# A change to a kernel

A Trainium2 kernel in raw Bass. Each change is traced through the code before it is run; then its result is given, and at the end why.

## The inputs

From the reference program:

~~~python
kernel_name = 'mk_adaln_d1_jaxref_r8_41a9a2'
_drawn_inputs = setup_inputs
def setup_inputs(seed: int=0):
    np.random.seed(seed)
    _w = jnp.asarray
    def _L0_attn_setup():
        import jax, jax.numpy as jnp
        import numpy as np
        NUM_HEADS = 16
        key = jax.random.key(seed)
        k1, k2, k3 = jax.random.split(key, 3)
        B, S, H = (2, 256, 256)
        x = jax.random.normal(k1, (B, S, H), dtype=jnp.float32)
        lim_qkv = (6.0 / (H + 3 * H)) ** 0.5
        lim_out = (6.0 / (H + H)) ** 0.5
        Wqkv = jax.random.uniform(k2, (3 * H, H), jnp.float32, -lim_qkv, lim_qkv)
        bqkv = jnp.zeros((3 * H,), jnp.float32)
        Wout = jax.random.uniform(k3, (H, H), jnp.float32, -lim_out, lim_out)
        bout = jnp.zeros((H,), jnp.float32)
        return {'x': x, 'Wqkv': Wqkv, 'bqkv': bqkv, 'Wout': Wout, 'bout': bout}
    _L0_attn_in = _L0_attn_setup()
    def _L0_ffn_setup():
        import jax, jax.numpy as jnp
        import numpy as np
        E, H, I = (8, 256, 512)
        TOP_K = 1
        B, S = (1, 256)
        key = jax.random.key(seed)
        ks = jax.random.split(key, 7)
        std = 0.02
        return {'hidden_states': jax.random.normal(ks[0], (B, S, H), dtype=jnp.float32), 'router_w': jax.random.normal(ks[1], (E, H), dtype=jnp.float32) * std, 'gate_up_proj': jax.random.normal(ks[2], (E, H, 2 * I), dtype=jnp.float32) * std, 'down_proj': jax.random.normal(ks[3], (E, I, H), dtype=jnp.float32) * std, 'shared_gate_w': jax.random.normal(ks[4], (H, I), dtype=jnp.float32) * std, 'shared_up_w': jax.random.normal(ks[5], (H, I), dtype=jnp.float32) * std, 'shared_down_w': jax.random.normal(ks[6], (I, H), dtype=jnp.float32) * std}
    _L0_ffn_in = _L0_ffn_setup()
    _L0_c = _w((lambda *s: np.random.randn(*s).astype(np.float32) * 0.05)(4, 256))
    _L0_wmod = _w((lambda *s: np.random.randn(*s).astype(np.float32) * 0.05)(256, 6 * 256) * 256 ** (-0.5))
    _d = {'L0_attn_x': _L0_attn_in['x'], 'L0_attn_Wqkv': _L0_attn_in['Wqkv'], 'L0_attn_bqkv': _L0_attn_in['bqkv'], 'L0_attn_Wout': _L0_attn_in['Wout'], 'L0_attn_bout': _L0_attn_in['bout'], 'L0_ffn_router_w': _L0_ffn_in['router_w'], 'L0_ffn_gate_up_proj': _L0_ffn_in['gate_up_proj'], 'L0_ffn_down_proj': _L0_ffn_in['down_proj'], 'L0_ffn_shared_gate_w': _L0_ffn_in['shared_gate_w'], 'L0_ffn_shared_up_w': _L0_ffn_in['shared_up_w'], 'L0_ffn_shared_down_w': _L0_ffn_in['shared_down_w'], 'L0_c': _L0_c, 'L0_wmod': _L0_wmod}
    _x0 = _d['L0_attn_x']
    _d['L0_attn_x'] = jax.random.normal(jax.random.fold_in(jax.random.key(seed), 1), (4, 512, 256), dtype=_x0.dtype)
    del _x0
    return _d
def setup_inputs(seed=0):
    import zlib
    import numpy as np
    out = dict(_drawn_inputs(seed))
    spreads = {'L0_attn_bqkv': (0.0, 0.309), 'L0_attn_bout': (0.0, 0.332)}
    factors = {'L0_ffn_router_w': 8.0,
     'L0_ffn_gate_up_proj': 8.0,
     'L0_ffn_down_proj': 8.0,
     'L0_ffn_shared_gate_w': 8.0,
     'L0_ffn_shared_up_w': 8.0,
     'L0_ffn_shared_down_w': 8.0}
    for name, (base, spread) in spreads.items():
        noise = np.random.default_rng([zlib.crc32(name.encode()), seed]).standard_normal(out[name].shape)
        drawn = base * np.exp(spread * noise) if base else spread * noise
        out[name] = jnp.asarray(drawn.astype(out[name].dtype))
    for name, factor in factors.items():
        out[name] = (out[name] * factor).astype(out[name].dtype)
    return out
~~~

## The kernel

This version passes the check below. Parts that the changes do not touch are left out, as marked.

~~~python
import numpy as np
import concourse.bass as bass
from concourse import mybir
from contextlib import ExitStack
F32, F16, BF16, I32 = mybir.dt.float32, mybir.dt.float16, mybir.dt.bfloat16, mybir.dt.int32
U32 = mybir.dt.uint32
ALU = mybir.AluOpType
ACT = mybir.ActivationFunctionType
AX = mybir.AxisListType
P = 128
B, S, H = 4, 512, 256
NH, HD = 16, 16
E, I = 8, 512
TT = S // P
NT = B * TT
KC = H // P
FC = I // P
RT = NT + E - 1
WS = 64.0
EPS = 1e-5
WE = KC * 2 * I + FC * H
WX = 2 * WE
ROW = 520
OOB = 1 << 20
NEG = -1e30
UNITS = 11
BU = 4 * UNITS
CUM = [4, 8, 10, 11]
STEP = 1024
GR = 4
YR = 4
NEAR = 3
GAP = 10240
SPLIT_AT = 5
DEEP = 1
POOL_UNITS = (9, 11, 13, 15)
NG = 4
def group_heads(g):
    return g % 2, 4 * (g // 2)
def place(e):
    return (E - e) * WX + (GAP if E - e >= NEAR else 0)
def query_units():
    return [(0, 0, 4), (1, 0, 2), (1, 2, 2)] + [(t, i, 1) for t in (2, 3) for i in range(4)]
def key_units():
    return [(0, i, 1) for i in range(4)] + [(1, i, 1) for i in range(4)] + [(2, 0, 2), (2, 2, 2), (3, 0, 4)]
SIDE = [(1, "max", 0, 1), (4, "v", 1, 0), (5, "stats1", 2, 0), (6, "v", 1, 1),
# ... lines 47 to 53 left out
LAST = [(3, "up", 0, 0), (7, "hidden", 0, 0), (8, "up", 0, 1), (12, "hidden", 0, 1), (13, "up", 0, 2),
        (17, "hidden", 0, 2), (18, "up", 0, 3), (24, "hidden", 0, 3), (28, "down", 0, 0),
        (31, "down", 0, 1)]
def side_jobs(b, n):
    early = 6 if b < 0 else 0
    jobs = [(job, b + d, part) for at, job, d, part in SIDE
            if at - (min(early, at - 2) if d == 2 else 0) == n and 0 <= b + d < B]
    if b == B - 1:
        jobs += [(job, c, part) for at, job, c, part in LAST if at == n]
    return jobs
def build(nc, x, wqkvT, bqkv, bqkc, woutT, bout, rwT, gup, down, sgw, suw, sdw, cT, wmod, out):
    ctx = ExitStack()
    with ctx:
        def sb(name, shape, dt=F32):
            return ctx.enter_context(nc.sbuf_tensor(name, shape, dt))
        def sem(name):
            return ctx.enter_context(nc.semaphore(name))
        qk_d = nc.dram_tensor("qk_d", [2, 2, NH, 3, HD, S], F16).ap()
        ng_d = nc.dram_tensor("ng_d", [2, 2, 2, 32, P], F16).ap()
        mod_d = nc.dram_tensor("mod_d", [B, 4 * H], F32).ap()
        gb_d = nc.dram_tensor("gb_d", [B, H], F32).ap()
        xs_d = nc.dram_tensor("xs_d", [RT * P, ROW // 2], U32).ap()
        W = sb("W", [P, (E + 1) * WX + GAP], F16)
# ... lines 77 to 94 left out
        ij_i = sb("ij_i", [P, NT], I32)
        it_i = sb("it_i", [P, RT], I32)
        iw = sb("iw", [P, E])
        ij = sb("ij", [P, NT])
        it = sb("it", [P, RT])
        cs = sb("cs", [P, 2, KC, B])
        sac = sb("sac", [P, KC, B])
# ... lines 102 to 130 left out
        pos_i = sb("pos_i", [P, NT], I32)
        tec = sb("tec", [P, RT, E])
        tef = sb("tef", [P, RT])
        te_i = sb("te_i", [P, RT], I32)
        teg = sb("teg", [P, RT])
        srow = sb("srow", [P, NT])
        fillb = sb("fillb", [P, ROW], F16)
        fill = fillb[:, :]
        at = [0]
        def early(cols, dt=F32):
            n = cols * (2 if dt == F32 else 1)
            v = W[:, at[0]:at[0] + n]
            at[0] += n
            return v.bitcast(F32) if dt == F32 else v
# ... lines 145 to 165 left out
        PT = [probs[:, pt_at[j]:pt_at[j] + 4 * (S - P * j)].rearrange("p (i n) -> p i n", i=4)
# ... lines 167 to 179 left out
        gbr = [h2T[:, n // 2, n % 2, S:2 * S].bitcast(F32) for n in range(GR)]
        ry = [h2T[:, n // 2, n % 2, 2 * S:3 * S].bitcast(F32) for n in range(YR)]
        rhT = hT.rearrange("p s f n -> p (s f n)").rearrange("p (r s f n) -> p r s f n", r=4, s=2, f=FC)[:, 0:2]
        bank = [ctx.enter_context(nc.psum_tensor(f"bank{i}", [P, 512], F32)) for i in range(8)]
        S0, S1, T0, T1, T2, OTb, M0, M1 = bank
        SB = [S0, S1, T2]
        def t_bank(N):
            return [T0, T1][N % 2] if N < BU * (B - 1) else [T0, T1, T2][N % 3]
# ... lines 188 to 250 left out
        s_r = sem("s_r")
        s_lg = sem("s_lg")
        s_dv = sem("s_dv")
        s_po = sem("s_po")
        s_eld = [sem(f"s_eld{r}") for r in range(4)]
        s_eh = sem("s_eh")
        s_el = sem("s_el")
        s_elp = sem("s_elp")
        s_g = sem("s_g")
        s_u = sem("s_u")
        s_silu = sem("s_silu")
        s_hid = sem("s_hid")
        s_hh = sem("s_hh")
        s_hl = sem("s_hl")
        s_y = sem("s_y")
        s_ye = sem("s_ye")
        s_x3 = sem("s_x3")
        s_out = sem("s_out")
        s_fill = sem("s_fill")
        s_oh = sem("s_oh")
        s_rank = sem("s_rank")
        s_pos = sem("s_pos")
        s_te = sem("s_te")
        s_top = sem("s_top")
        s_sg = sem("s_sg")
        s_srow = sem("s_srow")
        s_sct = sem("s_sct")
        s_ld = [sem(f"s_ld{r}") for r in range(NT)]
        s_gbr = [sem(f"s_gbr{r}") for r in range(GR)]
        s_rxt = sem("s_rxt")
        s_rxe = sem("s_rxe")
        s_rg = sem("s_rg")
        s_ru = sem("s_ru")
        s_rsilu = sem("s_rsilu")
        s_rhid = sem("s_rhid")
        s_rht = sem("s_rht")
        s_rhh = sem("s_rhh")
        s_rhl = sem("s_rhl")
        s_ry = sem("s_ry")
        s_rye = sem("s_rye")
        s_add = sem("s_add")
        QU, KU = query_units(), key_units()
        def side_bank(job, c, k):
            tail = {"attn": [T0, T1], "out": [T2, OTb], "h2": [T0, T1], "route": [T2]}
            head = {"turn": [M1, M0], "qk": [M1, M0, S0, S1]}
            if c == 0 and job in head:
                return head[job][k]
            return tail[job][k] if c == B - 1 and job in tail else M1
        def released(job, c, k):
            return {"down": (s_ye, TT * c + 2 * (k + 1)),
                    "max": (s_neg, 2 * c + k + 1), "v": (s_v, TT * c + 2 * (k + 1)),
                    "attn": (s_atl, KC * c + k + 1), "turn": (s_h32, KC * c + k + 1),
                    "out": (s_x2, TT * c + 2 * (k + 1)), "qk": (s_q32, 4 * c + k + 1),
                    "h2": ((s_hta, s_htd)[k % 2], c + 1), "route": (s_lg, c + 1)}[job]
        unit_list = [(E - i, u) for i in (0, 1, 2, 3, 4, 8, 5, 6, 7) for u in range(3)]
        def split_done(n):
            by_pool = n in POOL_UNITS
            return (s_elp if by_pool else s_el,
                    sum((m in POOL_UNITS) == by_pool for m in range(n + 1)))
        def slot(n):
            return n % 3 if n < 12 else (n - 12) % 4
        def staged(n):
            if slot(n) < 3:
                return stage[:, slot(n), :].rearrange("p (s n) -> p s n", s=4)
            return h2T[:, :, :, 0:S].bitcast(F32).rearrange("p a k n -> p (a k) n")
        def loaded_count(n):
            return 32 * sum(slot(m) == slot(n) for m in range(n + 1))
        def weights(n, part):
            e, u = unit_list[n]
            c = place(e) + STEP * u + part * WE
            return W[:, c:c + STEP].rearrange("p (s n) -> p s n", s=4)
        def up_banks(n):
            return (S0, S1) if n < FC * DEEP or n % 2 == 0 else (M0, M1)
        NU = len(unit_list)
        def early_splits(b, gr):
            if b == B - 2:
                return range(gr, gr + 1) if gr < 3 else range(0)
            if b == B - 1:
                return range(3 + 2 * gr, 5 + 2 * gr) if gr < 3 else range(0)
            return range(0)
        def ffn_splits(n):
            return (2, 1, 1, 1, 1, 1, 2, 2, 2, 2, 2, 1)[n - FC * DEEP]
# ... lines 333 to 336 left out
        def _(sp):
# ... lines 338 to 351 left out
            def qk_out(b, f):
                r = b % 2
                for a, j, part in ((0, 0, 0), (0, 2, 0), (1, 0, 2), (1, 1, 2), (0, 1, 1), (1, 2, 3)):
                    if (a, j) == (0, 0):
                        sp.wait_ge(s_qh, 4 * b + 2 * (f + 1))
                    if (a, j) == (0, 1):
                        sp.wait_ge(s_ql, 4 * b + 2 * (f + 1))
                    sp.dma_start(qk_d[r, a, 8 * f:8 * f + 8, j], qk16[:, part, f]).then_inc(s_qkw[r][f], 16)
# ... lines 360 to 374 left out
            def mod_rows(b):
                r = b % 2
                if b >= 2:
                    sp.wait_ge(s_rl, TT * (b - 1))
                sp.dma_start(bc[:, r, :], mod_d[b, 0:3 * H].partition_broadcast(P)).then_inc(s_bc[r], 16)
            def maxima_out(b, f):
                sp.wait_ge(s_neg, 2 * b + f + 1)
                sp.dma_start(ng_d[b % 2, f].rearrange("s p q -> p s q"), negm[:, :, :]).then_inc(s_ngw, 16)
            def maxima(b, f):
                r = b % 2
                sp.wait_ge(s_ngw, 16 * (2 * b + f + 1))
                src = ng_d[r, f].rearrange("s (two i t) q -> two s i (t q)", two=2, i=4)
                for par in range(2):
                    sp.dma_start(qs[r][P - 2:P, 4 * f:4 * f + 4, par], src[par]).then_inc(s_ng[r][f], 16)
# ... lines 389 to 413 left out
            for b in range(-1, B):
# ... lines 415 to 417 left out
                if 0 <= b < B - 1:
                    if b == 0:
                        sp.wait_ge(s_const, 5)
                    tiles = slice(8 * b, min(RT, 8 * (b + 1)))
                    sp.dma_start(xs_d.rearrange("(n p) w -> p n w", p=P)[:, tiles],
                                 fill.bitcast(U32).unsqueeze(1).to_broadcast([P, tiles.stop - tiles.start, ROW // 2])
# ... lines 424 to 426 left out
                    loaded += 1
                if b < 0:
                    qk_out(1, 0)
                    stacks(1, 0)
                if b + 1 < B:
                    maxima_out(b + 1, 0)
                    maxima(b + 1, 0)
                if 2 <= b + 2 < B:
                    qk_out(b + 2, 0)
                    stacks(b + 2, 0)
                if b + 2 < B:
                    qk_out(b + 2, 1)
                if 0 < b + 1 < B:
                    mod_rows(b + 1)
                if b + 2 < B:
                    stacks(b + 2, 1)
                if b < 0:
                    sp.wait_ge(s_m4, 1)
                    sp.dma_start(mod_d[:, :], m4[:, :]).then_inc(s_md, 16)
                    sp.dma_start(gb_d[:, :], m4[:, 3 * H:4 * H]).then_inc(s_md, 16)
                    sp.wait_ge(s_md, 32)
                    mod_rows(0)
                    sp.dma_start(gbb[:, :, :], mod_d[:, 3 * H:4 * H].partition_broadcast(P)).then_inc(s_gbb, 16)
            def result(b):
                sp.wait_ge(s_x3, TT * (b + 1))
                sp.dma_start(out[b].rearrange("(t p) n -> p t n", p=P),
                             x_sb[:, TT * b:TT * (b + 1), :]).then_inc(s_out, 16)
            for b in range(DEEP):
                result(b)
            for n in range(loaded, NU):
                expert_load(n)
            sp.wait_ge(s_sct, 16 * NT)
            for r in range(NT):
                sp.dma_start(row[:, r, :].bitcast(U32), xs_d[P * r:P * (r + 1), :]).then_inc(s_ld[r], 16)
            for b in range(DEEP, B):
                result(b)
            for r in range(NT, RT):
                q = r - NT
                sp.wait_ge(s_rhid, q + 1)
                sp.wait_ge(s_rxt, q + 1)
                sp.wait_ge(s_add, 16 * (q + 1))
                sp.dma_start(row[:, q, :].bitcast(U32), xs_d[P * r:P * (r + 1), :]).then_inc(s_ld[q], 16)
        @block.gpsimd
        def _(po):
            g = nc.gpsimd
            n_po = [0]
            def link(ins):
                n_po[0] += 1
                ins.then_inc(s_po, 1)
                po.wait_ge(s_po, n_po[0])
            link(g.memset(ident[:, :], 0.0))
            link(g.affine_select(out=ident[:, :], in_=ident[:, :], compare_op=ALU.not_equal, fill=1.0,
                                 base=0, pattern=[[-1, P]], channel_multiplier=1))
            g.tensor_copy(ident16[:, :], ident[:, :])
            g.memset(neghalf[:, :], -0.5).then_inc(s_const, 1)
            po.wait_ge(s_const, 1)
            def constants():
                link(g.tensor_copy(identb[:, :], ident[:, :]))
                link(g.memset(maskb[:, :], 0.0))
                g.affine_select(out=maskb[:, :], in_=maskb[:, :], compare_op=ALU.is_ge, fill=NEG,
                                base=0, pattern=[[-1, P]], channel_multiplier=1).then_inc(s_const, 1)
                po.wait_ge(s_const, 2)
                link(g.memset(v1[0], 1.0))
                g.memset(v1[1], 1.0).then_inc(s_const, 1)
                po.wait_ge(s_const, 3)
                g.memset(qs[1].rearrange("p h two n -> p (h two n)").bitcast(F32), 0.0).then_inc(s_const, 1)
                po.wait_ge(s_const, 4)
                link(g.memset(fill, 0.0))
                g.memset(fill[:, 514:516].bitcast(I32), OOB).then_inc(s_const, 1)
                g.memset(ones16[:, :], 1.0)
                g.memset(onesE[:, :], 1.0)
                link(g.memset(tri16[:, :], 1.0))
                g.affine_select(out=tri16[:, :], in_=tri16[:, :], compare_op=ALU.is_ge, fill=0.0,
                                base=-1, pattern=[[1, P]], channel_multiplier=-1)
                g.iota(iw_i[:, :], pattern=[[-1, E]], base=E, channel_multiplier=0)
                g.iota(ij_i[:, :], pattern=[[P, NT]], base=0, channel_multiplier=0)
                link(g.iota(it_i[:, :], pattern=[[1, RT]], base=0, channel_multiplier=0))
                g.tensor_copy(iw[:, :], iw_i[:, :])
                g.tensor_copy(ij[:, :], ij_i[:, :])
                g.tensor_copy(it[:, :], it_i[:, :])
                g.iota(row32[:, :, 257].bitcast(I32), pattern=[[P, NT]], base=0, channel_multiplier=1)
                g.iota(row32[:, :, 258].bitcast(I32), pattern=[[1, B], [0, TT]], base=0, channel_multiplier=0)
                link(g.memset(row32[:, :, 259], 0.0))
            def rstd(ve, mv, rs, b, ready, done):
                c = slice(TT * b, TT * (b + 1))
                po.wait_ge(ready, b + 1)
                link(g.tensor_scalar(ve[:, c], mv[:, c, 1], EPS, 0.0, ALU.add, ALU.add))
                g.tensor_tensor(rs[:, c], ve[:, c], neghalf[:, :], ALU.pow).then_inc(done, 1)
            def modulation_rows(part):
                if part == 0:
                    po.wait_ge(s_mr, 2)
                    g.tensor_copy(m4[:, H:2 * H], mraw[:, H:2 * H])
                    g.tensor_scalar(m4[:, 2 * H:3 * H], mraw[:, 2 * H:3 * H], 1.0, 0.0, ALU.add, ALU.add)
                gate = slice(3 * H * part, 3 * H * part + H)
                sign, size = m4t[:, 0:H], m4t[:, H:2 * H]
                link(g.tensor_scalar(sign, mraw[:, gate], 0.0, 2.0, ALU.is_ge, ALU.mult))
                link(g.tensor_scalar(sign, sign, -1.0, 0.0, ALU.add, ALU.add))
                link(g.tensor_tensor(size, mraw[:, gate], sign, ALU.mult))
                link(g.tensor_scalar(size, size, 0.25, 0.0, ALU.max, ALU.add))
                i = g.tensor_tensor(m4[:, gate], sign, size, ALU.mult)
                if part == 0:
                    link(i)
                else:
                    i.then_inc(s_m4, 1)
                    po.wait_ge(s_m4, 1)
            def h_low(b, k):
                po.wait_ge(s_h32, KC * b + k + 1)
                if b and k == 0:
                    po.wait_ge(s_qkv, 6 * b)
                g.tensor_tensor(h1[:, 1, k], h32[:, k], h1[:, 0, k], ALU.subtract).then_inc(s_h1l, 1)
            def qk_low(b, u):
                po.wait_ge(s_q32, 4 * b + u + 1)
                if b and u % 2 == 0:
                    po.wait_ge(s_qkw[(b - 1) % 2][u // 2], 16 * 6 * ((b - 1) // 2 + 1))
                g.tensor_tensor(qk16[:, 2 * (u % 2) + 1, u // 2], q32[:, u % 2],
                                qk16[:, 2 * (u % 2), u // 2], ALU.subtract).then_inc(s_ql, 1)
            def bias_x(b):
                po.wait_ge(s_bc[b % 2], 16 * (b // 2 + 1))
                po.wait_ge(s_xn, TT * (b + 1))
                if b == 0:
                    po.wait_ge(s_bias, 48)
                link(g.tensor_tensor(bga, boutb, bc[:, b % 2, 0:H], ALU.mult))
                for t in range(TT):
                    i = g.tensor_tensor(x_sb[:, TT * b + t], x_sb[:, TT * b + t], bga, ALU.add)
                link(i)
                g.tensor_copy(ve1[0:1, 0:1], ve1[0:1, 0:1]).then_inc(s_xb, 1)
            def mask(G, j):
                po.wait_ge(s_exp, UNITS * G + CUM[j])
                d = PT[j][:, :, 0:P]
                g.affine_select(out=d, in_=d, compare_op=ALU.is_ge, fill=0.0, base=0,
                                pattern=[[0, 4], [1, P]], channel_multiplier=-1).then_inc(s_msk, 1)
            def modulate2(b, t):
                po.wait_ge(s_hm, TT * b + t + 1 - (2 if b == B - 1 else 0))
                link(g.tensor_tensor(h2f[:, t], h2f[:, t], bc[:, b % 2, 2 * H:3 * H], ALU.mult))
                g.tensor_tensor(h2f[:, t], h2f[:, t], bc[:, b % 2, H:2 * H], ALU.add).then_inc(s_h2, 1)
            def split_low(n):
                po.wait_ge(s_eh, n + 1)
                link(g.tensor_scalar(staged(n), staged(n), WS, 0.0, ALU.mult, ALU.add))
                g.tensor_tensor(weights(n, 1), staged(n), weights(n, 0), ALU.subtract).then_inc(s_elp, 1)
            rstd(ve1, mv1, rs1, 0, s_mv, s_rstd)
# ... lines 567 to 583 left out
                            rstd(ve1, mv1, rs1, c, s_mv, s_rstd)
                        elif job == "turn":
                            h_low(c, k)
                        elif job == "qk":
                            qk_low(c, k)
                        elif job == "stats2":
                            rstd(ve2, mv2, rs2, c, s_mv2, s_rstd2)
                        elif job == "scale2":
                            modulate2(c, k)
                        elif job == "bias":
                            bias_x(c)
            split_low(9)
            rstd(ve2, mv2, rs2, B - 1, s_mv2, s_rstd2)
            for t in (2, 3):
                modulate2(B - 1, t)
            for n in (11, 13, 15):
                split_low(n)
            po.wait_ge(s_pos, 1)
            po.wait_ge(s_srow, 1)
            po.wait_ge(s_fill, 16 * (B - 1))
            for n in range(NT):
                g.indirect_dma_start(xs_d, bass.IndirectOffsetOnAxis(ap=pos_i[:, n:n + 1].bitcast(U32), axis=0),
                                     row[:, n, :].bitcast(U32), None).then_inc(s_sct, 16)
            def gate_rows(r):
                po.wait_ge(s_ld[r % NT], 16 * (r // NT + 1))
                if r == 0:
                    po.wait_ge(s_u, FC * B)
                if r >= GR:
                    po.wait_ge(s_rye, r - GR + 1)
                g.indirect_dma_start(gbr[r % GR], None, gb_d,
                                     bass.IndirectOffsetOnAxis(ap=row32[:, r % NT, 258:259].bitcast(U32), axis=0)
                                     ).then_inc(s_gbr[r % GR], 16)
            for r in range(4):
                gate_rows(r)
            po.wait_ge(s_out, 16 * B)
            for r in range(RT):
                po.wait_ge(s_rye, r + 1)
                g.indirect_dma_start(out.rearrange("b s n -> (b s) n"),
                                     bass.IndirectOffsetOnAxis(ap=row32[:, r % NT, 257:258].bitcast(U32), axis=0),
                                     ry[r % YR], None, bounds_check=B * S - 1, oob_is_err=False,
                                     compute_op=ALU.add).then_inc(s_add, 16)
                if r + 4 < RT:
                    gate_rows(r + 4)
                po.wait_ge(s_add, 16 * (r + 1))
        @block.scalar
        def _(ac):
            a = nc.scalar
            ac.wait_ge(s_c, 16)
            a.activation(cs[:, 1], cs[:, 0], ACT.Silu).then_inc(s_sc, 1)
            ac.wait_ge(s_wq, 16)
            a.activation(wq16[:, 0], wq_s, ACT.Copy, scale=WS).then_inc(s_wh, 1)
            def other_high():
                ac.wait_ge(s_wo, 32)
                a.activation(wo16[:, 0], wo_s, ACT.Copy, scale=WS).then_inc(s_wh, 1)
                a.activation(rw16[:, 0], rw_s[:, :, :], ACT.Copy, scale=WS).then_inc(s_wh, 1)
            def h_parts(b, k):
                ac.wait_ge(s_xt, KC * b + k + 1)
                if b == 0 and k == 0:
                    ac.wait_ge(s_col, 1)
                if b and k == 0:
                    ac.wait_ge(s_qkv, 6 * b)
                    ac.wait_ge(s_ql, 4 * b)
                for dst, s in ((h1[:, 0, k], s_h1h), (h32[:, k], s_h32)):
                    a.activation(dst, side_bank("turn", b, k)[:, :], ACT.Identity, bias=sac[:, k, b:b + 1],
                                 scale=cac[:, k, b:b + 1]).then_inc(s, 1)
            def qk_parts(b, u):
                ac.wait_ge(s_qkv, 6 * b + u + 1)
                if b and u % 2 == 0:
                    ac.wait_ge(s_qkw[(b - 1) % 2][u // 2], 16 * 6 * ((b - 1) // 2 + 1))
                if u >= 2:
                    ac.wait_ge(s_ql, 4 * b + u - 1)
                else:
                    ac.wait_ge(s_h1l, KC * (b + 1))
                isk = u % 2
                for dst, s in ((qk16[:, 2 * isk, u // 2], s_qh), (q32[:, u % 2], s_q32)):
                    a.activation(dst, side_bank("qk", b, u)[:, :], ACT.Identity,
                                 bias=bqk[:, 2 * isk + u // 2:2 * isk + u // 2 + 1],
                                 scale=1.0 / WS if isk else 0.25 / WS).then_inc(s, 1)
            def exps(N):
                G, n = N // UNITS, N % UNITS
                j, i, m = KU[n]
                w = S - P * j
                ac.wait_ge(s_st, N + 1)
                if i == 0 and G:
                    ac.wait_ge(s_pv, 4 * (G - 1) + j + 1)
                a.activation(PT[j][:, i:i + m, :],
                             t_bank(N)[:, 0:m * w].rearrange("p (i n) -> p i n", i=m),
                             ACT.Exp).then_inc(s_exp, 1)
            def outs(G):
                ac.wait_ge(s_pv, 4 * G + 4)
                if G >= 2:
                    ac.wait_ge(s_rt, G - 1)
                a.activation(OTs[:, G % 2], OTb[:, :], ACT.Copy).then_inc(s_ote, 1)
            def attn_high(b, k):
                ac.wait_ge(s_at, KC * b + k + 1)
                if b and k == 0:
                    ac.wait_ge(s_o, TT * b)
                a.activation(aT[:, 0, k], side_bank("attn", b, k)[:, :], ACT.Copy).then_inc(s_ath, 1)
            def rows_high(b, t):
                n = TT * b + t
                if b == B - 1 and t < 2:
                    ac.wait_ge(s_h2v, t + 1)
                elif b == B - 1:
                    ac.wait_ge(s_h2, n - 1)
                else:
                    ac.wait_ge(s_h2, n + 1)
                a.activation(row[:, n, 0:H], h2f[:, t], ACT.Copy).then_inc(s_rh, 1)
            def h2_high(b):
                ac.wait_ge(s_ht, 2 * b + 1)
                a.activation(h2T[:, 0, :, S * b:S * (b + 1)],
                             side_bank("h2", b, 0)[:, :].bitcast(F16).rearrange("p (k n) -> p k n", k=KC),
                             ACT.Copy).then_inc(s_hta, 1)
# ... lines 696 to 710 left out
            def silu(n):
                ac.wait_ge(s_g, n + 1)
                if n == 0:
                    ac.wait_ge(s_pv, 16 * (B - 1))
                if n >= 2:
                    ac.wait_ge(s_hid, n - 1)
                deep = n < FC * DEEP
                a.activation(g32[:, n % 2], up_banks(n)[0][:, :], ACT.Tanh if deep else ACT.Silu,
                             scale=0.5 / WS if deep else 1.0 / WS).then_inc(s_silu, 1)
            def hidden_high(n):
                ac.wait_ge(s_hid, n + 1)
                if n >= FC and n % FC == 0:
                    ac.wait_ge(s_y, TT * (n // FC))
                a.activation(hT[:, 0, n % FC], hid[:, n % 2], ACT.Copy).then_inc(s_hh, 1)
# ... lines 725 to 733 left out
            for b in range(-1, B):
                for n in range(BU):
                    G = NG * b + n // UNITS
# ... lines 737 to 779 left out
            def routed_high(r):
                ac.wait_ge(s_rht, r + 1)
                if r >= 2:
                    ac.wait_ge(s_ry, r - 1)
                a.activation(rhT[:, r % 2, 0].rearrange("p f n -> p (f n)"), T1[:, :],
                             ACT.Copy).then_inc(s_rhh, 1)
            for r in range(RT + 1):
                if r:
                    routed_high(r - 1)
                if r < RT:
                    ac.wait_ge(s_rg, r + 1)
                    if r >= 2:
# ... lines 792 to 795 left out
        def _(ve):
            v = nc.vector
            n_dv = [0]
            def link(ins):
                n_dv[0] += 1
                ins.then_inc(s_dv, 1)
                ve.wait_ge(s_dv, n_dv[0])
            def stats1(b):
                ve.wait_ge(s_x[b], 16)
                for t in range(TT):
                    i = v.bn_stats(st1[:, TT * b + t], x_sb[:, TT * b + t])
                link(i)
                for t in range(TT):
                    i = v.bn_aggr(mv1[:, TT * b + t], st1[:, TT * b + t])
                i.then_inc(s_mv, 1)
            def norm1(b):
                ve.wait_ge(s_rstd, b + 1)
                ve.wait_ge(s_mv, b + 1)
                if b:
                    ve.wait_ge(s_xt, KC * b)
                for t in range(TT):
                    n = TT * b + t
                    v.tensor_scalar(xn[:, t], x_sb[:, n], mv1[:, n, 0:1], rs1[:, n:n + 1],
                                    ALU.subtract, ALU.mult).then_inc(s_xn, 1)
            def v_out(b, k):
                ve.wait_ge(s_qkv, 6 * b + 5 + k)
                if k == 0 and b == 0:
                    ve.wait_ge(s_const, 3)
                if k == 0 and b >= 2:
                    ve.wait_ge(s_pv, 16 * (b - 1))
                for t in (2 * k, 2 * k + 1):
                    dst = v1[b % 2][:, NH * 17 * t:NH * 17 * (t + 1)].rearrange("p (h d) -> p h d", d=17)
                    src = M1[:, H * (t % 2):H * (t % 2 + 1)].rearrange("p (h d) -> p h d", d=HD)
                    v.scalar_tensor_tensor(dst[:, :, 0:HD], src, 1.0 / WS,
                                           bvb.rearrange("p (h d) -> p h d", d=HD),
                                           ALU.mult, ALU.add).then_inc(s_v, 1)
            def modulation_columns():
                ve.wait_ge(s_mc, 1)
                ve.wait_ge(s_bias, 48)
                v.tensor_copy(sac[:, :, :], T2[:, 0:8].rearrange("p (k b) -> p k b", k=KC))
                v.tensor_scalar(cac[:, :, :], T2[:, 8:16].rearrange("p (k b) -> p k b", k=KC),
                                1.0, None, ALU.add)
                v.tensor_scalar(bqk[:, 0:2], bqk[:, 0:2], 0.25, None, ALU.mult).then_inc(s_col, 1)
            def low_qkv():
                ve.wait_ge(s_wh, 1)
                v.scalar_tensor_tensor(wq16[:, 1], wq_s, WS, wq16[:, 0], ALU.mult,
                                       ALU.subtract).then_inc(s_wl, 1)
            def low_others():
                ve.wait_ge(s_wh, 3)
                v.scalar_tensor_tensor(wo16[:, 1], wo_s, WS, wo16[:, 0], ALU.mult, ALU.subtract)
                v.scalar_tensor_tensor(rw16[:, 1], rw_s[:, :, :], WS, rw16[:, 0], ALU.mult,
                                       ALU.subtract).then_inc(s_wl, 1)
            def maxima(N):
                b, gr = N // BU, N % BU // UNITS
                t, i, m = QU[N % UNITS]
                w = P * (t + 1)
                par, hp0 = group_heads(gr)
                ve.wait_ge(s_s1, N + 1)
                if N % BU == 0 and b >= 2:
                    ve.wait_ge(s_mt, 2 * (b - 1))
                v.tensor_reduce(mx_v[:, b % 2, hp0 // 4, par, i:i + m, t],
                                SB[N % 3][:, 0:m * w].rearrange("p (i n) -> p i n", i=m),
                                AX.X, ALU.max).then_inc(s_mx, 1)
            def negate(b, f):
                ve.wait_ge(s_mt, 2 * b + f + 1)
                if b or f:
                    ve.wait_ge(s_ngw, 16 * (2 * b + f))
                link(v.tensor_scalar(negm[:, 0], M1[0:32, 0:P], -1.0, None, ALU.mult))
                v.scalar_tensor_tensor(negm[:, 1], M1[0:32, 0:P], -1.0, negm[:, 0], ALU.mult,
                                       ALU.subtract).then_inc(s_neg, 1)
            def normalise(G):
                b, gr = G // NG, G % NG
                ve.wait_ge(s_rt, G + 1)
                if b and gr == 0:
                    ve.wait_ge(s_at, KC * b)
                src = M0[:, :].rearrange("p (t i d) -> p t i d", t=TT, i=4)
                r = rec[:, G % 2, :].rearrange("p (t i) -> p t i", t=TT)
                link(v.reciprocal(r, src[:, :, :, HD]))
                par, hp0 = group_heads(gr)
                dst = an.rearrange("p t (h two d) -> p two t h d", two=2, d=HD)[:, par, :, hp0:hp0 + 4]
                v.tensor_tensor(dst, src[:, :, :, 0:HD], r.unsqueeze(3).to_broadcast([P, TT, 4, HD]),
                                ALU.mult).then_inc(s_nrm, 1)
            def attn_low(b, k):
                ve.wait_ge(s_ath, KC * b + k + 1)
                if b and k == 0:
                    ve.wait_ge(s_o, TT * b)
                v.tensor_tensor(aT[:, 1, k], side_bank("attn", b, k)[:, :], aT[:, 0, k],
                                ALU.subtract).then_inc(s_atl, 1)
            def residual(b, k):
                for t in (2 * k, 2 * k + 1):
                    n = TT * b + t
                    if t % 2 == 0:
                        ve.wait_ge(s_o, n + 2)
                    if t == 0:
                        ve.wait_ge(s_xb, b + 1)
                        if b:
                            ve.wait_ge(s_rl, TT * b)
                    link(v.scalar_tensor_tensor(o1[:, t], side_bank("out", b, k)[:, H * (t % 2):H * (t % 2 + 1)],
                                                1.0 / WS, bc[:, b % 2, 0:H], ALU.mult, ALU.mult))
                    v.tensor_tensor(x_sb[:, n], x_sb[:, n], o1[:, t], ALU.add).then_inc(s_x2, 1)
            def stats2(b):
                ve.wait_ge(s_x2, TT * (b + 1))
                for t in range(TT):
                    i = v.bn_stats(st2[:, TT * b + t], x_sb[:, TT * b + t])
                link(i)
                for t in range(TT):
                    i = v.bn_aggr(mv2[:, TT * b + t], st2[:, TT * b + t])
                i.then_inc(s_mv2, 1)
            def scale2(b, t):
                n = TT * b + t
                ve.wait_ge(s_mv2, b + 1)
                ve.wait_ge(s_rstd2, b + 1)
                v.tensor_scalar(h2f[:, t], x_sb[:, n], mv2[:, n, 0:1], rs2[:, n:n + 1],
                                ALU.subtract, ALU.mult).then_inc(s_hm, 1)
            def modulate2(b, t):
                ve.wait_ge(s_hm, TT * (b + 1))
                link(v.tensor_tensor(h2f[:, t], h2f[:, t], bc[:, b % 2, 2 * H:3 * H], ALU.mult))
                v.tensor_tensor(h2f[:, t], h2f[:, t], bc[:, b % 2, H:2 * H], ALU.add).then_inc(s_h2v, 1)
            def rows_low(b, t):
                n = TT * b + t
                ve.wait_ge(s_rh, n + 1)
                v.tensor_tensor(row[:, n, H:2 * H], h2f[:, t], row[:, n, 0:H], ALU.subtract).then_inc(s_rl, 1)
            def h2_low(b):
                ve.wait_ge(s_ht, 2 * b + 2)
                v.tensor_copy(h2T[:, 1, :, S * b:S * (b + 1)],
                              side_bank("h2", b, 1)[:, :].bitcast(F16).rearrange("p (k n) -> p k n", k=KC)
                              ).then_inc(s_htd, 1)
            def logits(b):
                ve.wait_ge(s_r, b + 1)
                v.tensor_scalar(lg[:, TT * b:TT * (b + 1), :],
                                side_bank("route", b, 0)[:, 0:TT * E].rearrange("p (t e) -> p t e", t=TT),
                                1.0 / WS, None, ALU.mult).then_inc(s_lg, 1)
            def split_low(n):
                if n in POOL_UNITS:
                    return
                ve.wait_ge(s_eh, n + 1)
                v.scalar_tensor_tensor(weights(n, 1), staged(n), WS, weights(n, 0), ALU.mult,
                                       ALU.subtract).then_inc(s_el, 1)
            def hidden(n):
# ... lines 935 to 940 left out
                if n < FC * DEEP:
                    scale = 0.5 / WS ** 2
                    link(v.scalar_tensor_tensor(g32[:, n % 2], g32[:, n % 2], 1.0, up_banks(n)[0][:, :],
                                                ALU.add, ALU.mult))
                v.scalar_tensor_tensor(hid[:, n % 2], up_banks(n)[1][:, :], scale, g32[:, n % 2],
                                       ALU.mult, ALU.mult).then_inc(s_hid, 1)
            def hidden_low(n):
                ve.wait_ge(s_hh, n + 1)
                ve.wait_ge(s_hid, n + 1)
                if n >= FC and n % FC == 0:
                    ve.wait_ge(s_y, TT * (n // FC))
                v.tensor_tensor(hT[:, 1, n % FC], hid[:, n % 2], hT[:, 0, n % FC], ALU.subtract).then_inc(s_hl, 1)
            def add_shared(n):
                ve.wait_ge(s_ye, n + 1)
                v.tensor_tensor(x_sb[:, n], x_sb[:, n], yo[:, n % 2], ALU.add).then_inc(s_x3, 1)
            def shared_out(b, half):
                for t in (2 * half, 2 * half + 1):
# ... lines 958 to 981 left out
            for b in range(-1, B):
                for n in range(BU):
                    G = NG * b + n // UNITS
# ... lines 985 to 1036 left out
            def slots():
# ... lines 1038 to 1040 left out
                link(v.tensor_tensor(cmpc[:, :, :], count.unsqueeze(2).to_broadcast([P, E, NT]),
                                     ij[:, :].unsqueeze(1).to_broadcast([P, E, NT]), ALU.is_gt))
                link(v.tensor_reduce(ntile[:, :], cmpc[:, :, :], AX.X, ALU.add))
                link(v.tensor_tensor_scan(ends[:, :], onesE[:, :], ntile[:, :], 0.0, ALU.mult, ALU.add))
                link(v.tensor_tensor(base[:, :], ends[:, :], ntile[:, :], ALU.subtract))
                link(v.tensor_scalar(base[:, :], base[:, :], float(P), None, ALU.mult))
                link(v.tensor_tensor(posf[:, :, :], rank, base[:, :].unsqueeze(1).to_broadcast([P, NT, E]),
                                     ALU.add))
                link(v.tensor_tensor(posf[:, :, :], posf[:, :, :], oh[:, :, :], ALU.mult))
                link(v.tensor_reduce(posr[:, :], posf[:, :, :], AX.X, ALU.add))
                v.tensor_copy(pos_i[:, :], posr[:, :]).then_inc(s_pos, 1)
                link(v.tensor_tensor(tec[:, :, :], it[:, :].unsqueeze(2).to_broadcast([P, RT, E]),
                                     ends[:, :].unsqueeze(1).to_broadcast([P, RT, E]), ALU.is_ge))
                link(v.tensor_reduce(tef[:, :], tec[:, :, :], AX.X, ALU.add))
                link(v.tensor_scalar(teg[:, :], tef[:, :], E - NEAR + 0.5, float(GAP), ALU.is_lt, ALU.mult))
                link(v.tensor_scalar(tef[:, :], tef[:, :], -float(WX), float(E * WX), ALU.mult, ALU.add))
                v.tensor_tensor(te_i[:, :], tef[:, :], teg[:, :], ALU.add).then_inc(s_te, 1)
                ve.wait_ge(s_sg, 1)
                v.tensor_scalar(row32[:, :, 256], srow[:, :], 1.0 / WS, None, ALU.mult).then_inc(s_srow, 1)
# ... lines 1060 to 1068 left out
                    stats2(B - 1)
                if n == 6:
                    for t in (2, 3, 0, 1):
                        scale2(B - 1, t)
                    for t in (0, 1):
                        modulate2(B - 1, t)
                if n == 9:
                    logits(B - 1)
                    route()
                    shared_out(1, 0)
                    slots()
                if n == 10:
                    shared_out(1, 1)
                if n == 13:
                    shared_out(2, 0)
                    shared_out(2, 1)
                if n > FC * DEEP:
                    hidden_low(n - 1)
                if n == 6:
                    for t in range(TT):
                        rows_low(B - 1, t)
                if n == 8:
                    h2_low(B - 1)
                for _ in range(ffn_splits(n)):
                    split_low(split)
                    split += 1
            hidden_low(NT - 1)
            def rows_in(r):
                ve.wait_ge(s_rxt, r + 1)
                if r >= 2:
                    ve.wait_ge(s_ru, r - 1)
                v.tensor_copy(xT[r % 2], T0[:, 0:256].bitcast(F16)).then_inc(s_rxe, 1)
            def routed_low(r):
                ve.wait_ge(s_rhh, r + 1)
                v.tensor_tensor(rhT[:, r % 2, 1].rearrange("p f n -> p (f n)"), T1[:, :],
                                rhT[:, r % 2, 0].rearrange("p f n -> p (f n)"), ALU.subtract).then_inc(s_rhl, 1)
            def routed_out(r):
                ve.wait_ge(s_ry, r + 1)
                ve.wait_ge(s_gbr[r % GR], 16 * (r // GR + 1))
                if r >= YR:
                    ve.wait_ge(s_add, 16 * (r - YR + 1))
                v.scalar_tensor_tensor(ry[r % YR], [T2, OTb][r % 2][:, 0:H], 1.0 / WS, gbr[r % GR],
                                       ALU.mult, ALU.mult).then_inc(s_rye, 1)
            rows_in(0)
            shared_out(B - 1, 0)
            shared_out(B - 1, 1)
            for r in range(RT + 1):
                if r:
                    routed_low(r - 1)
                if r + 1 < RT:
                    rows_in(r + 1)
                if r >= 2:
                    routed_out(r - 2)
                if r < RT:
                    ve.wait_ge(s_ru, r + 1)
                    ve.wait_ge(s_rsilu, r + 1)
                    if r >= 2:
                        ve.wait_ge(s_rht, r - 1)
                    v.scalar_tensor_tensor(hid[:, r % 2], [S1, M1][r % 2][:, :], row32[:, r % NT, 256:257],
                                           g32[:, r % 2], ALU.mult, ALU.mult).then_inc(s_rhid, 1)
            routed_out(RT - 1)
        @block.tensor
        def _(pe):
            t_ = nc.tensor
            def split_mm(outp, pairs, **kw):
                prods = [p for (ah, al, bh, bl) in pairs for p in ((ah, bh), (ah, bl), (al, bh))]
                for n, (l, r) in enumerate(prods):
                    i = t_.matmul(outp, l, r, start=(n == 0), stop=(n == len(prods) - 1), **kw)
                return i
            def modulation_columns():
                pe.wait_ge(s_sc, 1)
                pe.wait_ge(s_wm, 16)
                for c in range(4):
                    for k in range(KC):
                        i = t_.matmul(T2[:, 4 * c:4 * c + 4], wm[:, k, P * c:P * (c + 1)], cs[:, 1, k],
                                      start=(k == 0), stop=(k == KC - 1))
                i.then_inc(s_mc, 1)
            def modulation_rows():
                pe.wait_ge(s_wmr, 16)
                for c, bk in enumerate((T0, T1)):
                    for k in range(KC):
                        i = t_.matmul(bk[0:B, :], cs[:, 1, k], wm[:, k, 512 * (c + 1):512 * (c + 2)],
                                      start=(k == 0), stop=(k == KC - 1))
                i.then_inc(s_mp, 1)
            last_job = []
            def take_bank(job, c, k):
                if last_job:
                    pe.wait_ge(*released(*last_job[-1]))
                last_job.append((job, c, k))
            def turn(b, k):
                pe.wait_ge(s_xn, TT * (b + 1))
                for t in range(TT):
                    i = t_.transpose(side_bank("turn", b, k)[:, P * t:P * (t + 1)], xn[:, t, P * k:P * (k + 1)], ident[:, :])
                i.then_inc(s_xt, 1)
            def project_qk(b, u):
                pe.wait_ge(s_wl, 1)
                pe.wait_ge(s_h1l, KC * (b + 1))
                c = H * (u % 2) + P * (u // 2)
                split_mm(side_bank("qk", b, u)[:, :], [(wq16[:, 0, k, c:c + P], wq16[:, 1, k, c:c + P], h1[:, 0, k], h1[:, 1, k])
                                    for k in range(KC)]).then_inc(s_qkv, 1)
            def project_v(b, half):
                for t in (2 * half, 2 * half + 1):
                    sl = slice(P * t, P * (t + 1))
                    i = split_mm(M1[:, H * (t % 2):H * (t % 2 + 1)],
                                 [(h1[:, 0, k, sl], h1[:, 1, k, sl], wq16[:, 0, k, 2 * H:3 * H],
                                   wq16[:, 1, k, 2 * H:3 * H]) for k in range(KC)])
                i.then_inc(s_qkv, 1)
# ... lines 1176 to 1198 left out
            def max_turn(b, f):
                pe.wait_ge(s_mx, BU * b + BU // 2 * (f + 1))
                t_.transpose(M1[0:32, 0:P], mx[:, b % 2, f], ident[:, :]).then_inc(s_mt, 1)
# ... lines 1202 to 1236 left out
            def turn_out(G):
                pe.wait_ge(s_ote, G + 1)
                if G:
                    pe.wait_ge(s_nrm, G)
                for t in range(TT):
                    q = t_.transpose(M0[:, P * t:P * (t + 1)], OTs[:, G % 2, P * t:P * (t + 1)], ident[:, :])
                q.then_inc(s_rt, 1)
            def attn_turn(b, k):
                pe.wait_ge(s_nrm, NG * (b + 1))
                if b == B - 1:
                    pe.wait_ge(s_exp, BU * B)
                for t in range(TT):
                    q = t_.transpose(side_bank("attn", b, k)[:, P * t:P * (t + 1)],
                                     an[:, t, P * k:P * (k + 1)], ident[:, :])
                q.then_inc(s_at, 1)
            def output(b, half):
                pe.wait_ge(s_atl, KC * (b + 1))
                if b == 0:
                    pe.wait_ge(s_wl, 2)
                for t in (2 * half, 2 * half + 1):
                    sl = slice(P * t, P * (t + 1))
                    split_mm(side_bank("out", b, half)[:, H * (t % 2):H * (t % 2 + 1)],
                             [(aT[:, 0, k, sl], aT[:, 1, k, sl], wo16[:, 0, k], wo16[:, 1, k])
                              for k in range(KC)]).then_inc(s_o, 1)
            def h2_turn(b, part):
                pe.wait_ge(s_rl, TT * (b + 1))
                o = side_bank("h2", b, part)[:, :].bitcast(F16)
                for k in range(KC):
                    for t in range(TT):
                        q = t_.transpose(o[:, S * k + P * t:S * k + P * (t + 1)],
                                         row[:, TT * b + t, H * part + P * k:H * part + P * (k + 1)],
                                         ident16[:, :])
                q.then_inc(s_ht, 1)
            def router(b):
                pe.wait_ge(s_hta, b + 1)
                pe.wait_ge(s_htd, b + 1)
                for t in range(TT):
                    sl = slice(S * b + P * t, S * b + P * (t + 1))
                    q = split_mm(side_bank("route", b, 0)[:, E * t:E * (t + 1)],
                                 [(h2T[:, 0, k, sl], h2T[:, 1, k, sl], rw16[:, 0, k], rw16[:, 1, k])
                                  for k in range(KC)])
                q.then_inc(s_r, 1)
            def we(e, part, k_or_f, lo, n, is_down=False):
                c = place(e) + part * WE + (KC * 2 * I + H * k_or_f if is_down else 2 * I * k_or_f) + lo
                return W[:, c:c + n]
# ... lines 1282 to 1327 left out
            for b in range(-1, B):
                for n in range(BU):
                    G = NG * b + n // UNITS
# ... lines 1331 to 1405 left out
            def rows_turn(r):
                pe.wait_ge(s_ld[r % NT], 16 * (r // NT + 1))
                if r:
                    pe.wait_ge(s_rxe, r)
                if r < 2:
                    pe.wait_ge(s_ye, (TT * (B - 2) if r == 0 else TT * (B - 1)) + 1)
                o = T0[:, 0:256].bitcast(F16)
                for c in range(4):
                    q = t_.transpose(o[:, P * c:P * (c + 1)], row[:, r % NT, P * c:P * (c + 1)], ident16[:, :])
                q.then_inc(s_rxt, 1)
            def up_half(r, off, half, bk, s):
                pairs = []
                for k in range(KC):
                    c = 2 * I * k + half
                    pairs.append((xT[r % 2][:, P * k:P * (k + 1)], xT[r % 2][:, H + P * k:H + P * (k + 1)],
                                  W[:, bass.ds(off + c, I)], W[:, bass.ds(off + (c + WE), I)]))
                split_mm(bk[:, :], pairs).then_inc(s, 1)
            def hidden_turn(r):
                pe.wait_ge(s_rhid, r + 1)
                if r:
                    pe.wait_ge(s_rhl, r)
                else:
                    pe.wait_ge(s_ye, NT)
                for f in range(FC):
                    q = t_.transpose(T1[:, P * f:P * (f + 1)], hid[:, r % 2, P * f:P * (f + 1)], ident[:, :])
                q.then_inc(s_rht, 1)
            def down_rows(r, off):
                pe.wait_ge(s_rhl, r + 1)
                if r >= 2:
                    pe.wait_ge(s_rye, r - 1)
                pairs = []
                for f in range(FC):
                    c = KC * 2 * I + H * f
                    pairs.append((rhT[:, r % 2, 0, f], rhT[:, r % 2, 1, f],
                                  W[:, bass.ds(off + c, H)], W[:, bass.ds(off + (c + WE), H)]))
                split_mm([T2, OTb][r % 2][:, 0:H], pairs).then_inc(s_ry, 1)
# ... lines 1442 to 1445 left out
            offs = {}
            for r in range(RT + 1):
                if r:
                    hidden_turn(r - 1)
                if r < RT:
                    offs[r] = t_.value_load(te_i[0:1, r:r + 1], min_val=0, max_val=E * WX + GAP)
                    pe.wait_ge(s_rxe, r + 1)
# ... lines 1453 to 1458 left out
                    if r == 0:
                        shared_down(B - 1, 0)
                        shared_down(B - 1, 1)
                    if r + 1 < RT:
                        rows_turn(r + 1)
                    up_half(r, offs[r], I, uk, s_ru)
                if r:
                    down_rows(r - 1, offs[r - 1])
_INS = ["x", "wqkvT", "bqkv", "bqkc", "woutT", "bout", "rwT", "gup", "down", "sgw", "suw", "sdw", "cT", "wmod"]
def kernel(L0_attn_x, L0_attn_Wqkv, L0_attn_bqkv, L0_attn_Wout, L0_attn_bout, L0_ffn_router_w,
# ... lines 1469 to 1480 left out
    for name in _INS:
        a = np.ascontiguousarray(given[name])
        arrays["in_" + name] = a
        args.append(nc.dram_tensor("in_" + name, a.shape, mybir.dt.from_np(a.dtype), kind="ExternalInput").ap())
    args.append(nc.dram_tensor("out_0", (B, S, H), F32, kind="ExternalOutput").ap())
# ... lines 1486 to 1489 left out
~~~

## The check

Each version is built for the chip and then run in the instruction-level simulator with its race detector on. The run must end, and the outputs must be finite and agree with the reference within bounds. A version can fail by a data race, a semaphore race, a deadlock, NaN or inf, wrong values, a read of memory that it has not written, or a refusal by the build. The simulator fills memory that was never written with NaN and refuses most reads of bytes that still belong to an earlier tile.

## Change 1, to the kernel above

~~~diff
--- before.py
+++ after.py
@@ -288,7 +288,7 @@
         s_rhl = sem("s_rhl")
         s_ry = sem("s_ry")
         s_rye = sem("s_rye")
-        s_add = sem("s_add")
+        s_add = [sem(f"s_add{r}") for r in range(YR)]
         QU, KU = query_units(), key_units()
         def side_bank(job, c, k):
             tail = {"attn": [T0, T1], "out": [T2, OTb], "h2": [T0, T1], "route": [T2]}
@@ -464,7 +464,7 @@
                 q = r - NT
                 sp.wait_ge(s_rhid, q + 1)
                 sp.wait_ge(s_rxt, q + 1)
-                sp.wait_ge(s_add, 16 * (q + 1))
+                sp.wait_ge(s_add[q % YR], 16 * (q // YR + 1))
                 sp.dma_start(row[:, q, :].bitcast(U32), xs_d[P * r:P * (r + 1), :]).then_inc(s_ld[q], 16)
         @block.gpsimd
         def _(po):
@@ -621,10 +621,11 @@
                 g.indirect_dma_start(out.rearrange("b s n -> (b s) n"),
                                      bass.IndirectOffsetOnAxis(ap=row32[:, r % NT, 257:258].bitcast(U32), axis=0),
                                      ry[r % YR], None, bounds_check=B * S - 1, oob_is_err=False,
-                                     compute_op=ALU.add).then_inc(s_add, 16)
+                                     compute_op=ALU.add).then_inc(s_add[r % YR], 16)
                 if r + 4 < RT:
                     gate_rows(r + 4)
-                po.wait_ge(s_add, 16 * (r + 1))
+            for k in range(YR):
+                po.wait_ge(s_add[k], 16 * sum(r % YR == k for r in range(RT)))
         @block.scalar
         def _(ac):
             a = nc.scalar
@@ -1106,7 +1107,7 @@
                 ve.wait_ge(s_ry, r + 1)
                 ve.wait_ge(s_gbr[r % GR], 16 * (r // GR + 1))
                 if r >= YR:
-                    ve.wait_ge(s_add, 16 * (r - YR + 1))
+                    ve.wait_ge(s_add[r % YR], 16 * (r // YR))
                 v.scalar_tensor_tensor(ry[r % YR], [T2, OTb][r % 2][:, 0:H], 1.0 / WS, gbr[r % GR],
                                        ALU.mult, ALU.mult).then_inc(s_rye, 1)
             rows_in(0)
~~~

### Trace

1. The diff, hunk by hunk.
 - Semaphores: `s_add` becomes a list of YR = 4 semaphores, indexed by r % 4.
 - sp reload loop: `sp.wait_ge(s_add, 16 * (q + 1))` becomes `s_add[q % YR], 16 * (q // YR + 1)`; it guards the reload of `row[:, q, :]`.
 - Pool loop: the scatter-add into `out` increments `s_add[r % YR]`; the per-iteration wait `po.wait_ge(s_add, 16 * (r + 1))` goes, and four waits follow the loop.
 - Vector `routed_out`: the wait guarding `ry[r % YR]` becomes `s_add[r % YR], 16 * (r // YR)`.

2. Constants: NT = 4·4 = 16, RT = 16 + 8 − 1 = 23, so r runs 0..22 and q runs 0..6. Slots 0, 1, 2 get 6 additions each (r = 0,4,..,20; 1,..,21; 2,..,22), slot 3 gets 5 (3,..,19). Final waits are 96, 96, 96, 80; all reachable.

3. Vector counts. At r = 4 the wait is `s_add[0]` ≥ 16, meaning addition 0. At r = 8 it is 32, additions 0 and 4. At r = 22 it is `s_add[2]` ≥ 80, additions 2,6,10,14,18. This is the previous use of `ry[2]`, so the buffer reuse is guarded.

4. Could two DMAs on one semaphore mix? Addition r waits `s_rye` ≥ r + 1, and `routed_out(r)` for r ≥ 4 waits for addition r − 4 in full. So addition 4 cannot be issued before `s_add[0]` holds 16. One semaphore has at most one DMA in flight, and value 16·k has one meaning. No semaphore ambiguity from these.

5. sp: q = 0 waits `s_add[0]` ≥ 16, q = 4 waits `s_add[0]` ≥ 32, q = 6 waits `s_add[2]` ≥ 32. Each is addition q itself, whose indices are `row32[:, q, 257:258]`. The DMA reload of row q therefore follows the offset read. Earlier additions need not be covered, since row q belongs to addition q and `gate_rows(q)`. `gate_rows(q)` reads column 258 of row q: its completion is awaited by Vector's `routed_out(q)` before `s_rye` q + 1, which precedes addition q. Ordered.

6. `gate_rows(r + 4)` writes `gbr[r % GR]`. It waits `s_rye` ≥ r + 1 for its own slot (r + 4 − GR + 1 = r + 1), which the loop also waits. The removed wait is not needed for gbr. For r + 4 ≥ 16, `po.wait_ge(s_ld[(r+4) % NT], 32)` holds the reloaded row. For r = 12 this is `s_ld[0]` ≥ 32, from sp q = 0, which needs `s_rhid` 1, `s_rxt` 1 and addition 0; all earlier. No cycle appears: pool now waits for less than before.

7. What did the removed wait order besides buffers? Additions into `out`. Addition r and r + 1 both have `compute_op=ALU.add` and the destination `out.rearrange("b s n -> (b s) n")`. Now for r = 0, 1: pool waits `s_rye` ≥ 1, issues addition 0, issues `gate_rows(4)`, waits `s_rye` ≥ 2, issues addition 1. Nothing between them waits `s_add[0]`. `routed_out(1)` waits `s_ry`, `s_gbr[1]` only; `routed_out(2)`, `routed_out(3)` similarly. Up to four additions can be open together.

8. Do they touch the same bytes? TOP_K = 1 and the sort puts each token in one position, so real rows are scattered to distinct tokens. Padding rows: `fill[:, 514:516].bitcast(I32)` holds OOB = 1 << 20, which is int32 column 257 of the row (514/2), above `bounds_check=B * S - 1` = 2047, so skipped. Values for distinct rows cannot lose additions to each other, so the numbers stay right. The Trainium skill's DMA page warns that accumulates on the same bytes need a wait on the earlier DMA; here the bytes differ at run time.

9. Does the race detector see the destination as those rows or as the whole of `out`? The access pattern given names all 2048 rows; the row set is data in SBUF. If the detector works from access patterns, additions 0 and 1 are two unordered read-modify-writes of one tensor. The printed code already has a comparison: sixteen scatters into `xs_d` are issued back to back, `for n in range(NT): g.indirect_dma_start(xs_d, ...).then_inc(s_sct, 16)`, with no wait between them and also a whole-tensor pattern. The original passes with that, so unordered indirect writes with distinct rows are accepted there. Those are plain writes and these accumulate, so a difference remains possible; nothing printed shows one.

10. First addition against the residual result: `po.wait_ge(s_out, 16 * B)` stays ahead of the loop and covers all plain writes of `out`. The four final waits cover the last additions, so the kernel end is held.

11. Hazard on `ry`: vector's write of `ry[r % 4]` at r = 4 needs addition 0 done, and addition 4 needs `s_rye` 5. Four new semaphores replace one, three more; the total cannot be formed from the printed lines, but the Trainium skill gives 256 per core.

12. Forecast: a pass. The riskiest access is addition r + 1 into `out` beside addition r; it is closed by distinct tokens per row and OOB padding. The remaining doubt is a whole-tensor view of accumulates by the detector, against which the unordered `xs_d` scatters speak.

Verdict before the run: it passes the check (chance of passing: 73 in 100).

### Result

The version passed the check. It also gave the right result on a Trainium2 chip.

## Why change 1 passed

A near version failed with a semaphore race:

~~~text
SemaphoreRace: Pool (I-816) increments semaphore 237:s_add from 16 to 32 and is not ordered after SP (I-313)'s wait for it >= 16, which can be met by Pool (I-807) (incremented it to 16) and also by this update: on hardware the wait may pass after either.
~~~

From that version to this one:

~~~diff
--- before.py
+++ after.py
@@ -289,5 +289,5 @@
         s_ry = sem("s_ry")
         s_rye = sem("s_rye")
-        s_add = sem("s_add")
+        s_add = [sem(f"s_add{r}") for r in range(YR)]
         QU, KU = query_units(), key_units()
         def side_bank(job, c, k):
@@ -465,5 +465,5 @@
                 sp.wait_ge(s_rhid, q + 1)
                 sp.wait_ge(s_rxt, q + 1)
-                sp.wait_ge(s_add, 16 * (q + 1))
+                sp.wait_ge(s_add[q % YR], 16 * (q // YR + 1))
                 sp.dma_start(row[:, q, :].bitcast(U32), xs_d[P * r:P * (r + 1), :]).then_inc(s_ld[q], 16)
         @block.gpsimd
@@ -622,8 +622,9 @@
                                      bass.IndirectOffsetOnAxis(ap=row32[:, r % NT, 257:258].bitcast(U32), axis=0),
                                      ry[r % YR], None, bounds_check=B * S - 1, oob_is_err=False,
-                                     compute_op=ALU.add).then_inc(s_add, 16)
+                                     compute_op=ALU.add).then_inc(s_add[r % YR], 16)
                 if r + 4 < RT:
                     gate_rows(r + 4)
-            po.wait_ge(s_add, 16 * RT)
+            for k in range(YR):
+                po.wait_ge(s_add[k], 16 * sum(r % YR == k for r in range(RT)))
         @block.scalar
         def _(ac):
@@ -1107,5 +1108,5 @@
                 ve.wait_ge(s_gbr[r % GR], 16 * (r // GR + 1))
                 if r >= YR:
-                    ve.wait_ge(s_add, 16 * (r - YR + 1))
+                    ve.wait_ge(s_add[r % YR], 16 * (r // YR))
                 v.scalar_tensor_tensor(ry[r % YR], [T2, OTb][r % 2][:, 0:H], 1.0 / WS, gbr[r % GR],
                                        ALU.mult, ALU.mult).then_inc(s_rye, 1)
~~~

The rule: a wait must be met only by the increments it is meant for. It comes from the message, and the Trainium skill's DMA page gives the hardware ground: two DMAs in flight sharing a semaphore can fill each other's count, because each engine posts its own +1.

Additions into `out` now overlap. Addition 1 needs only `s_rye` ≥ 2, so up to four may be open. `s_add[r % YR]` gives those four different semaphores. The next user of slot 0 is addition 4; it needs `s_rye` ≥ 5, and `routed_out(4)` first waits `ve.wait_ge(s_add[r % YR], 16 * (r // YR))`, here `s_add[0]` ≥ 16. So addition 0 has landed before addition 4 can increment, and SP's q = 0 wait for 16 has one meaning.

The near version kept a single `s_add` without the wait per addition. The message's increment from 16 to 32 (I-816, likely addition 1) could then also meet SP's wait for 16 (I-313, likely q = 0) beside I-807. On the chip SP could reload `row[:, 0, :]` before addition 0 finished; not run. The kernel before the change was protected by `po.wait_ge(s_add, 16 * (r + 1))`, which kept one addition open at a time.

The trace in hindsight. The forecast was right. Step 4 decided it: addition r waits for `s_rye` r + 1, which waits for addition r − 4 on the same slot, so "One semaphore has at most one DMA in flight". The counts hold: 6, 6, 6 and 5 additions, final waits 96, 96, 96, 80, and 80 at r = 22. Step 9's doubt, whether open accumulates into `out` count as a race, is settled for the simulator by the pass; the chip run gave the right result once. Step 8's claim that real rows go to distinct tokens rests partly on left-out lines of the ranking and of `slots`.

To carry over. When waits between DMAs that share a completion semaphore are removed, check each wait that counts only some of a semaphore's DMAs: every DMA it does not count must be ordered after that wait or after the full count of the DMAs it counts. Here, find the wait that orders a slot's next DMA after the full count of its previous one.
